# A change to a kernel

A Trainium2 kernel in raw Bass. Each change is traced through the code before it is run; then its result is given, and at the end why.

## The inputs

From the reference program:

~~~python
kernel_name = 'mk_macaron_d4_jaxref_r8_278f67'
~~~

The reference program's inputs, by name, type and shape:

~~~text
L0_attn_x: float32 [1, 2048, 128]
L0_attn_Wq: float32 [128, 1024]
L0_attn_Wk: float32 [128, 256]
L0_attn_Wv: float32 [128, 256]
L0_attn_Wconv: float32 [1536, 4]
L0_attn_Wa: float32 [128, 16]
L0_attn_Walpha: float32 [128, 16]
L0_attn_Wb: float32 [128, 4]
L0_attn_A_log: float32 [16]
L0_attn_dt_bias: float32 [16]
L0_attn_norm_w: float32 [64]
L0_attn_Wo: float32 [1024, 128]
L0_ffn_router_w: float32 [8, 128]
L0_ffn_router_b: float32 [8]
L0_ffn_expert_w: float32 [8, 128, 128]
L0_ffn_expert_b: float32 [8, 128]
L1_attn_W_in: float32 [128, 384]
L1_attn_b_in: float32 [384]
L1_attn_W_out: float32 [128, 128]
L1_attn_b_out: float32 [128]
L1_ffn_rw1: float32 [128, 128]
L1_ffn_rb1: float32 [128]
L1_ffn_rw2: float32 [128, 8]
L1_ffn_rb2: float32 [8]
L1_ffn_we1: float32 [8, 128, 512]
L1_ffn_be1: float32 [8, 512]
L1_ffn_we2: float32 [8, 512, 128]
L1_ffn_be2: float32 [8, 128]
L2_attn_guidance_trajectories: float32 [64, 128]
L2_ffn_router_gate: float32 [8, 128]
L2_ffn_w_gate: float32 [8, 512, 128]
L2_ffn_router_up: float32 [8, 128]
L2_ffn_w_up: float32 [8, 512, 128]
L2_ffn_router_down: float32 [8, 512]
L2_ffn_w_down: float32 [8, 128, 512]
L3_attn_a: float32 [128]
L3_attn_b: float32 [128]
L3_attn_w_out: float32 [128, 128]
L3_attn_b_out: float32 [128]
L3_ffn_router_w: float32 [128, 16]
L3_ffn_wg_r: float32 [16, 128, 32]
L3_ffn_wu_r: float32 [16, 128, 32]
L3_ffn_wd_r: float32 [16, 32, 128]
L3_ffn_wg_s: float32 [2, 128, 64]
L3_ffn_wu_s: float32 [2, 128, 64]
L3_ffn_wd_s: float32 [2, 64, 128]
~~~

## The kernel

This version passes the check below. Parts that the changes do not touch are left out, as marked.

~~~python
import numpy as np
import concourse.bass as bass
from concourse import mybir
from contextlib import ExitStack
F32 = mybir.dt.float32
BF16 = mybir.dt.bfloat16
ACT = mybir.ActivationFunctionType
ALU = mybir.AluOpType
AX = mybir.AxisListType
P = 128
D = 128
T = 2048
TB = 512
NB = T // TB
# ... lines 15 to 20 left out
SLOT_TILES = 2 * TPB + EXPERTS - 1
# ... lines 22 to 25 left out
        self.sem, self.start = sem, LEAD
    def at(self, n):
        return n + (self.start + 1)
class Later:
    def __init__(self, counter, by):
        self.counter, self.by, self.sem = counter, by, counter.sem
    def at(self, n):
        return self.counter.at(n + self.by)
class Kit:
# ... lines 35 to 46 left out
        self.bank = [psum[:, b * TB:(b + 1) * TB] for b in range(8)]
        self.two_banks = [psum[:, b * TB:(b + 2) * TB] for b in (0, 2, 4, 6)]
        self.row_pair = [psum[:, b * TB:(b + 2) * TB] for b in (0, 6)]
    def sbuf(self, name, shape, dtype=F32):
        return self.stack.enter_context(self.nc.sbuf_tensor(name, shape, dtype))
# ... lines 52 to 72 left out
class Norm:
    def __init__(self, k, st, xn, ring=None, variance_bank=1, early=False, later=0, centre_bank=0, ln="ln", copied_later=0, apart=False):
        self.k, self.xn, self.ring, self.early, self.apart = k, xn, ring, early, apart
# ... lines 76 to 83 left out
        self.normed = Later(k.counter(ln + "_normed"), later)
# ... lines 85 to 114 left out
    def act_deviation(self, act, n):
        act.wait_ge(self.variance.sem, self.variance.at(n))
        act.activation(self.sd[:, :], self.bank1[:, 0:P], ACT.Sqrt,
                       bias=self.k.ln_eps[:, :]).then_inc(self.deviation.sem, 1)
# ... lines 119 to 135 left out
class Route:
    def __init__(self, k, st, name, experts, routers, topk, denominator, rows, bias=None, later=0, bank=1, by_dma=False):
        self.k, self.E, self.R, self.topk, self.denominator, self.bias = k, experts, routers, topk, denominator, bias
        self.rows, self.bank1 = rows, k.bank[bank]
        W = self.W = experts * routers
# ... lines 141 to 149 left out
        self.sum = st(name + "_sum", [P, 2, G])
# ... lines 151 to 153 left out
        self.parts = None if by_dma else k.parts[name]
# ... lines 155 to 160 left out
        for i, (router, tokens) in enumerate(layers):
# ... lines 162 to 240 left out
    def dve_weigh_one(self, dve, expo, chosen):
        W, total, comb, rest = self.W, self.sum[:, 1, :], self.comb[:, :, :], self.rest[:, :, :]
        parts = [self.parts[:, :, part * W:(part + 1) * W] for part in range(3)]
# ... lines 244 to 280 left out
    def __init__(self, k, bias, later=0):
        self.k, self.d, self.bias, self.bank1, self.logT = k, k.desk, bias, k.bank[1], k.logT["route"]
# ... lines 283 to 343 left out
        for part, sign in ((0, -0.5), (1, 0.5)):
# ... lines 345 to 393 left out
class LinearDispatch:
    def __init__(self, k, later=0, bank=1):
# ... lines 396 to 458 left out
        for part, sign in ((0, -0.5), (1, 0.5)):
# ... lines 460 to 505 left out
    def row(self, n, r, i, j):
        at = (i * TPB + j) * ROUTERS + r
# ... lines 508 to 518 left out
class LinearDesk:
    def __init__(self, k, region):
        E, G, W = EXPERTS, TPB * ROUTERS, ROUTERS * EXPERTS
# ... lines 522 to 534 left out
        self.row = s("row", [P, NB, 2 * G], mybir.dt.uint32)
# ... lines 536 to 549 left out
        self.row = t("row", [P, NB, 2 * TPB], mybir.dt.uint32)
        self.tokens = t("tokens", [P, 2, TPB, D])
class Leftover:
    def __init__(self, k, gather, mix, turn, add, added, passed):
        self.k, self.gather, self.mix, self.turn, self.add, self.added, self.passed = k, gather, mix, turn, add, added, passed
    def wait(self, eng):
        eng.wait_ge(self.added.sem, self.added.at(NB - 1))
class WideWeights:
# ... lines 558 to 560 left out
        self.row_of = {("wide_route", n): self.first_row + n for n in range(NB)}
        self.here = k.counter("spread")
    def keep(self, sp, route, name, n):
        row = self.row_of[name, n]
# ... lines 565 to 571 left out
    def bring_block(self, sp, n):
        if n > 0:
            self.wait_block(sp, n - 1)
        row = self.row_of["wide_route", n]
        rows = self.k.row_store[row:row + 1, :, :].rearrange("i (c g) t -> i g c t", g=4)
# ... lines 577 to 579 left out
class Ahead:
    def __init__(self, k, st, stage, w, loaded, xn=None, banks=(1,), later=NB, norm_later=NB, centre_bank=0, bank=1, copied_later=0,
# ... lines 582 to 586 left out
        self.xn = k.xn if xn is None else xn
        self.token_bank = k.bank[token_bank]
        self.norm = Norm(k, st, self.xn, variance_bank=banks[0], later=norm_later, early=(stage in ("A1", "L1", "L2")),
                         centre_bank=centre_bank, copied_later=copied_later)
        self.second = Norm(k, st, self.xn, variance_bank=banks[1], later=norm_later, centre_bank=centre_bank if apart is None else apart,
                           early=(stage in ("L1", "L2")), copied_later=copied_later, apart=apart is not None) if len(banks) > 1 else None
# ... lines 593 to 690 left out
        for rows in k.slot_rows + k.linear_rows[0] + k.linear_rows[1]:
# ... lines 692 to 697 left out
        rows, a, b = self.where[name]
# ... lines 699 to 702 left out
        for part in range(3):
# ... lines 704 to 756 left out
        xn = k.xn
        rows = k.rows
        scaled = st("scaled", [P, 3, TB])
        norm = Norm(k, st, xn, variance_bank=5)
# ... lines 761 to 919 left out
def sorted_silu_ffn(k, w, loads=(), begun=None, follows=None, leave=False):
    nc, C = k.nc, 4
    TILES, RING, LAST, AHEAD = SLOT_TILES, 6, NB * SLOT_TILES - 1, 2
    HIDDEN = (0, 3, 4)
    with ExitStack() as s:
        st = lambda name, shape, dt=F32: s.enter_context(nc.sbuf_tensor(k.fresh(name), shape, dt))
        xn, d = k.xn, k.desk
# ... lines 927 to 933 left out
        norm = Norm(k, st, xn, early=True, centre_bank=5)
# ... lines 935 to 940 left out
        pre, hid = k.counter("hidden_pre"), k.counter("hidden_done")
# ... lines 942 to 948 left out
        early, linear = ahead and ahead.stage == "A1", ahead and ahead.stage == "L2"
# ... lines 950 to 1169 left out
        def _(act):
            def prepare(n, step):
# ... lines 1172 to 1175 left out
                elif step == "hidden":
                    act.wait_ge(r_pre.sem, r_pre.at(n))
                    act.activation(router_hidden[:, :], k.bank[1][:, :], ACT.Silu, bias=w["rb1"]).then_inc(r_hid.sem, 1)
# ... lines 1179 to 1190 left out
            def hidden_of(g):
                act.wait_ge(pre.sem, pre.at(g))
                act.wait_ge(y_ready.sem, y_ready.at(g - 3))
                for c in range(C):
                    act.activation(hidden[:, g % 3, c, :], k.bank[HIDDEN[g % 3]][:, c * P:(c + 1) * P], ACT.Silu,
                                   bias=ring[g % RING][:, C * P + c:C * P + c + 1]).then_inc(hid.sem, 1)
# ... lines 1197 to 1309 left out
def sorted_linear_ffn(k, w, loads=(), begun=None, follows=None, left=None):
    nc, C, HALVES, RING = k.nc, 4, 2 * TPB, 6
    TILES = ROUTERS * SLOT_TILES
# ... lines 1313 to 1315 left out
    with ExitStack() as s:
        st = lambda name, shape, dt=F32: s.enter_context(nc.sbuf_tensor(k.fresh(name), shape, dt))
        xn, d = k.xn, k.linear_desk
# ... lines 1319 to 1322 left out
        norm = Norm(k, st, xn, early=True, apart=True)
# ... lines 1324 to 1327 left out
        made, evicted = k.counter("lin_made"), k.counter("lin_evicted")
# ... lines 1329 to 1398 left out
        def _(pool):
            def at_tile(n, m):
                pool.wait_ge(made.sem, made.at(n * TILES + m))
# ... lines 1402 to 1408 left out
            def gather(n, when):
                step = 0
                for j, r in ((j, r) for j in range(TPB) for r in range(ROUTERS)):
# ... lines 1412 to 1417 left out
                    for i in range(2):
                        when(step)
                        step += 1
                        pool.indirect_dma_start(back[:, j % 2, 2 * r + i, :], None, k.linear_y[r][n % 2][:, :],
                                                route.row(n, r, i, j)).then_inc(gathered[j % 2].sem, 16)
# ... lines 1423 to 1436 left out
        def _(pe):
# ... lines 1438 to 1452 left out
            def expand(n, m):
# ... lines 1454 to 1465 left out
                pe.matmul(k.bank[bank_of(n, m)][:, :], turned[:, q % 2, t % 4, :],
                          w["up" if r else "gate"][:, bass.ds(experts[r][t] * TB, TB)], start=True, stop=True).then_inc(made.sem, 1)
# ... lines 1468 to 1499 left out
            def route_block(n, step):
                if n == NB:
                    return
                if step == 0:
                    pe.wait_ge(norm.normed.sem, norm.normed.at(n))
# ... lines 1505 to 1540 left out
            def down(n, q):
# ... lines 1542 to 1552 left out
                else:
                    into = [m for m in range(TILES) if bank_of(n + 1, m) == bank]
                    if into:
                        pe.wait_ge(evicted.sem, evicted.at((n + 1) * TILES + into[-1]))
# ... lines 1557 to 1560 left out
            def down_logits(n):
                if n == NB - 2 and ahead:
                    pe.wait_ge(ahead.second.normed.sem, ahead.second.normed.at(1))
# ... lines 1564 to 1611 left out
        def _(act):
# ... lines 1613 to 1617 left out
            def evict(n, m):
                i = n * TILES + m
                act.wait_ge(made.sem, made.at(i))
# ... lines 1621 to 1806 left out
def shared_routed_ffn(k, w, loads=(), begun=None, follows=None):
    nc, C = k.nc, 4
    C1 = C + 1
    with ExitStack() as s:
        st = lambda name, shape, dt=F32: s.enter_context(nc.sbuf_tensor(k.fresh(name), shape, dt))
        local = Carve(k.wide_tiles)
        xn = k.xn
# ... lines 1814 to 1816 left out
        norm = Norm(k, st, xn, variance_bank=7)
# ... lines 1818 to 1834 left out
        def normed(i, step):
# ... lines 1836 to 1847 left out
        def _(pe):
            def logits(n):
                pe.wait_ge(norm.normed.sem, norm.normed.at(n))
# ... lines 1851 to 1982 left out
        norm = Norm(k, st, driven, variance_bank=5)
# ... lines 1984 to 2059 left out
def window_attention(k, w, follows=None):
    nc, G, NT = k.nc, 64, T // P
    V = P + G
    with ExitStack() as s:
        st = Carve(k.big_upper)
        xn = st("xn", [P, NT, V])
        parts = st("parts", [P, NT, V + 1])
# ... lines 2067 to 2089 left out
        def two_banks(b, at=0):
# ... lines 2091 to 2093 left out
        def of(t, b):
# ... lines 2095 to 2185 left out
        def _(act):
# ... lines 2187 to 2189 left out
            def deviate(b):
# ... lines 2191 to 2195 left out
                act.activation(of(rstd, b), of(var, b), ACT.Sqrt, scale=1.0 / D, bias=k.ln_eps[:, :]).then_inc(deviation.sem, 1)
            def magnitude(b):
# ... lines 2198 to 2202 left out
                act.activation(of(mag, b), of(mag_sq, b), ACT.Sqrt).then_inc(mag_ready.sem, 1)
# ... lines 2204 to 2225 left out
            act.activation(parts[:, :, V:V + 1].rearrange("p t o -> p (t o)"), mag[:, :], ACT.Tanh, scale=2.0).then_inc(weight_ready.sem, 1)
# ... lines 2227 to 2245 left out
        def _(dve):
# ... lines 2247 to 2267 left out
            def keep_parts(b):
                dve.wait_ge(diffed.sem, diffed.at(b))
                dve.tensor_copy(parts[:, b * TPB:(b + 1) * TPB, 0:V], two_banks(b, 2)[:, :, 0:V]).then_inc(parts_ready.sem, 1)
            def values(b):
                for t in range(TPB):
                    i = tile(b, t)
                    dve.tensor_scalar(parts[:, i, 0:P], parts[:, i, 0:P], weight[:, i:i + 1], None, ALU.mult)
                dve.wait_ge(exped.sem, exped.at(b))
                dve.reciprocal(of(total, b), of(total, b))
                dve.drain()
                dve.scalar_tensor_tensor(of(blend, b), of(total, b), 0.4, parts[:, b * TPB:(b + 1) * TPB, V], ALU.mult, ALU.mult)
                dve.drain()
                for t in range(TPB):
                    i = tile(b, t)
                    last = dve.tensor_scalar(parts[:, i, P:V], parts[:, i, P:V], blend[:, i:i + 1], None, ALU.mult)
                last.then_inc(values_ready.sem, 1)
            def invert_sums(b):
# ... lines 2285 to 2287 left out
                dve.reciprocal(of(wsum, b), of(wsum, b)).then_inc(sum_ready.sem, 1)
# ... lines 2289 to 2336 left out
def softmax_attention(k, w, scratch, follows=None):
    nc = k.nc
    HEADS, HD, GH = 16, 8, 4
    GROUPS, KT, QB = HEADS // GH, T // P, NB
    STEPS = GROUPS * QB
    SCALE = HD ** -0.5
# ... lines 2343 to 2348 stand in the diff
    q_parts, k_parts, row_parts, inverse_rows = scratch
    with ExitStack() as s:
        st = lambda name, shape, dt=F32: s.enter_context(nc.sbuf_tensor(k.fresh(name), shape, dt))
        xn = k.xn[:, :]
        q_ops = k.big_low[:, 0:8192].bitcast(BF16).rearrange("p (b q h t) -> p b q h t", b=2, q=QB, h=GH)
        group_cols = KT * GH * 32
        as_group = lambda t: t.rearrange("p (t h m) -> p t h m", h=GH, m=32)
        v_group = [as_group(xn), as_group(k.big_low[:, 8192:8192 + group_cols])]
        k_ops = st("k_ops", [P, 2, GH, T], BF16)
        row_k = [k.big_tail[:, b * (T // 2):(b + 1) * (T // 2)].bitcast(BF16) for b in range(2)]
        row_q = [k.first[:, b * (T // 2):(b + 1) * (T // 2)].bitcast(BF16) for b in range(2)]
        v_all = [t[:, :].bitcast(F32).rearrange("p (t c) -> p t c", c=P) for t in (k.rows, k.down_rows)]
        row_of = ((row_k[0], 0), (row_q[0], 1))
# ... lines 2362 to 2368 stand in the diff
        highest = low("highest", [P, 2, GH * TPB, 4])
        neg_max = low("neg_max", [P, GH * TPB])
        max_rest = low("max_rest", [P, GH * TPB])
        max_parts = low("max_parts", [P, P], BF16)
        max_rows = low("max_rows", [3 * GH * TPB, P], BF16)
# ... lines 2374 to 2381 stand in the diff
                 "ones_made", "inverse_kept",
                 "neg_made", "row_pre", "row_out", "row_made", "queries_loaded", "sums_packed")
        (pre, out, split, v_pre, v_out, v_ready, max_loaded, row_scores, row_max, max_split,
         max_turned, max_out, scores, expd, summed, sums_out, sums_dealt, inverted, inverse_back, normalised, y_ready,
         x_done, ones_made, inverse_kept, neg_made, row_pre, row_out, row_made, queries_loaded, packed) = (k.counter(x) for x in names)
        kept, loaded, rows_loaded = ([k.counter(f"{x}_{b}") for b in range(2)] for x in ("qk_kept", "operands_loaded", "rows_loaded"))
        def dma(counter, n):
            return n * 16 + counter.start
# ... lines 2390 to 2397 stand in the diff
        RING_OF = TILES_OF + 1
        TURN_SLOT = GH * (TURN_AT + 1)
        def ring_at(i, m):
            return i * RING_OF + m + (1 if m >= TURN_SLOT and i + 1 < STEPS else 0)
        def ring_bank(at):
            return k.bank[2 + at % 3]
        def wait_ring(eng, at):
# ... lines 2405 to 2410 left out
            else:
                eng.wait_ge(expd.sem, expd.at(i * TILES_OF + slot - (1 if slot > TURN_SLOT and i + 1 < STEPS else 0)))
        ahead = follows(k, Carve(k.big_low[:, 0:8 * TB]), later=0, banks=(1, 6), apart=6, token_bank=0, copied_later=NB) if follows else None
        def load_row_queries(eng, g):
            for h in range(GH):
                for qp in range(2):
                    for kp in range(2):
                        at = 32 * h + 16 * qp + 8 * kp
                        eng.dma_start(row_q[g % 2][at:at + 8, :], row_parts[qp, :, g * GH + h, :]).then_inc(rows_loaded[g % 2].sem, 16)
        with nc.Block() as block:
            @block.sync
            def _(sp):
                def store_parts(n, j):
                    sp.wait_ge(split.sem, split.at(2 * n + j))
                    for part in range(3):
                        src = parts[:, n % 2, j, part, :]
                        if j == 0:
                            sp.dma_start(q_parts[part, :, n, :, :].rearrange("d h t -> h d t"), src).then_inc(kept[n % 2].sem, 16)
# ... lines 2429 to 2431 left out
                        else:
                            sp.dma_start(k_parts[part, :, :, n * TB:(n + 1) * TB].rearrange("d h t -> h d t"),
                                         src).then_inc(kept[n % 2].sem, 16)
                def load_row_keys(g):
                    if g > 1:
                        sp.wait_ge(row_scores.sem, row_scores.at(PAIRS_OF * (g - 1) * QB - 1))
                    for h in range(GH):
                        for qp in range(2):
                            at = 32 * h + 16 * qp
# ... lines 2441 to 2446 stand in the diff
                    for qp in parts:
                        r = qp * 3 * HD
# ... lines 2449 to 2451 left out
                        sp.dma_start(k_ops[r:r + 3 * HD, g % 2, :, :].rearrange("d h t -> d (h t)"),
                                     k_parts[:, :, heads, :].rearrange("k d h t -> (k d) (h t)")).then_inc(loaded[g % 2].sem, 16)
                def load_first_keys(n):
                    sp.wait_ge(kept[n % 2].sem, dma(kept[n % 2], (n // 2 + 1) * STORES))
                    if n == 0:
                        sp.wait_ge(ones_made.sem, ones_made.at(0))
# ... lines 2458 to 2473 left out
                def deal_sums(i):
# ... lines 2475 to 2477 left out
                    sp.dma_start(inverse[:, :], sums[HD:P:32, i % 2, :]).then_inc(sums_dealt.sem, 16)
# ... lines 2479 to 2487 left out
                def pack_sums(i):
                    g, qb = divmod(i, QB)
                    sp.wait_ge(normalised.sem, normalised.at(i))
                    for h in range(GH):
                        at = HD * (g * GH + h)
                        sp.dma_start(attn[at:at + HD, qb * TB:(qb + 1) * TB], sums[32 * h:32 * h + HD, i % 2, :]).then_inc(packed.sem, 16)
# ... lines 2494 to 2516 left out
            def _(pool):
                def split_operand(n, j):
                    pool.wait_ge(out.sem, out.at(2 * n + j))
                    part = lambda p: parts[:, n % 2, j, p, :]
# ... lines 2521 to 2526 left out
                def split_max(i):
                    n = GH * TPB
                    pool.wait_ge(neg_made.sem, neg_made.at(i))
# ... lines 2530 to 2539 left out
                def values(g):
                    if g > 1:
                        pool.wait_ge(summed.sem, summed.at((g - 1) * QB * KT - 1))
                    bias = w["v_bias"][:, g * 32:(g + 1) * 32].rearrange("p (h d) -> p h d", d=HD)
                    for half in range(2):
                        at = slice(half * KT // 2, (half + 1) * KT // 2)
                        last = pool.tensor_tensor(v_group[g % 2][:, at, :, 0:HD],
                                                  v_all[half][:, :, g * 32:(g + 1) * 32].rearrange("p t (h d) -> p t h d", d=HD),
                                                  bias.unsqueeze(1).to_broadcast([P, KT // 2, GH, HD]), ALU.add)
                    last.then_inc(v_ready.sem, 1)
# ... lines 2550 to 2558 stand in the diff
                for n in range(NB):
                    for j in range(2):
# ... lines 2561 to 2565 left out
                for g in range(2):
                    pool.memset(v_group[g][:, :, :, HD:HD + 1], 1.0)
                pool.drain()
# ... lines 2569 to 2574 stand in the diff
                        values(i // QB + 1)
                    if i > 0:
                        normalise(i - 1)
                    if i + 1 < STEPS:
                        split_max(i + 1)
                if ahead:
# ... lines 2581 to 2604 stand in the diff
                                           start=True, stop=True)
                        mm.then_inc(v_pre.sem, 1)
                def row_pair(m):
                    i, hp, qt, kb = pair_at(m)
                    g = i // QB
# ... lines 2610 to 2616 stand in the diff
                        pe.wait_ge(rows_loaded[g % 2].sem, dma(rows_loaded[g % 2], ROW_OPERANDS * ((g + 1) // 2)))
                    if m > 1:
                        pe.wait_ge(row_max.sem, row_max.at(m - 2))
                    for h in (2 * hp, 2 * hp + 1):
                        rows = slice(32 * h, 32 * h + 32)
                        at = i % QB * TB + qt * P
                        mm = pe.matmul(k.row_pair[hp][:, (h % 2) * TB:(h % 2 + 1) * TB], row_q[g % 2][rows, at:at + P],
                                       row_k[g % 2][rows, kb * TB:(kb + 1) * TB], start=True, stop=True)
                    mm.then_inc(row_scores.sem, 1)
                def turn_max(i):
                    pe.wait_ge(max_split.sem, max_split.at(i))
                    if i == 0:
                        pe.wait_ge(row_max.sem, row_max.at(PAIRS_OF - 1))
                        into = k.bank[6]
                    else:
                        at = (i - 1) * RING_OF + TURN_SLOT
                        wait_ring(pe, at)
                        into = ring_bank(at)
                    pe.transpose(into[:, 0:P // 2].bitcast(BF16), max_parts[:, :],
                                 k.ident_bf[:, :]).then_inc(max_turned.sem, 1)
                def score(i, m):
                    g, kt, h = i // QB, m // GH, m % GH
# ... lines 2639 to 2649 left out
                def sum_values(i, kt):
                    g = i // QB
                    pe.wait_ge(expd.sem, expd.at(i * TILES_OF + (kt * GH + GH - 1)))
# ... lines 2653 to 2659 left out
                def turn_last():
                    pe.wait_ge(sums_out.sem, sums_out.at(STEPS - 1))
# ... lines 2662 to 2664 left out
                    pe.wait_ge(inverted.sem, inverted.at(STEPS - 1))
# ... lines 2666 to 2674 left out
                def project_last():
                    others = (GROUPS - 1) * GH * HD
                    pe.wait_ge(packed.sem, dma(packed, GH * (STEPS - 1)))
                    pe.wait_ge(x_done.sem, x_done.at(QB - 2))
                    pe.matmul(k.bank[7][:, :], w["out"][0:others, 0:D], attn[0:others, (QB - 1) * TB:T], start=True, stop=False)
                    turn_last()
# ... lines 2681 to 2701 stand in the diff
                for i in range(STEPS):
# ... lines 2703 to 2709 stand in the diff
                                pe.wait_ge(x_done.sem, x_done.at(i - 1 - FIRST_PROJECTED))
                                row_pair(pair - 1)
                            if i > 0 or kt > 0:
                                sum_values(i if kt > 0 else i - 1, (kt - 1) % KT)
                        if h < GH - 1:
                            continue
                        if i == STEPS - 1 and ahead:
                            if kt == 0:
                                pe.wait_ge(row_max.sem, row_max.at(PAIRS_OF * STEPS - 1))
# ... lines 2719 to 2725 left out
                            elif kt == 4:
                                ahead.second.pe_spread(pe, 1)
                            elif kt == 5:
                                ahead.pe(pe, "tokens")
                        if kt == TURN_AT and i + 1 < STEPS:
                            turn_max(i + 1)
                        if more:
                            row_pair(pair)
# ... lines 2734 to 2755 stand in the diff
                        if n > 1:
                            act.wait_ge(kept[n % 2].sem, dma(kept[n % 2], STORES * (n // 2)))
                        act.activation(parts[:, n % 2, j, 0, :], made[:, :], ACT.Identity,
                                       bias=w["qk_bias"][:, j:j + 1]).then_inc(out.sem, 1)
                    else:
                        act.wait_ge(v_pre.sem, v_pre.at(n))
                        act.activation(v_all[n // 2][:, n % 2 * TPB:(n % 2 + 1) * TPB, :].rearrange("p t c -> p (t c)"), made[:, :],
                                       ACT.Copy).then_inc(v_out.sem, 1)
# ... lines 2764 to 2770 left out
                def exponential(i, m):
                    kt, h = m // GH, m % GH
                    act.wait_ge(scores.sem, scores.at(i * TILES_OF + m))
                    if h == 0 and (i > 0 or kt > 1):
                        act.wait_ge(summed.sem, summed.at(i * KT + kt - 2))
                    act.activation(probs[:, kt % 2, h, :], ring_bank(ring_at(i, m))[:, :], ACT.Exp, scale=SCALE).then_inc(expd.sem, 1)
                def copy_sums(i):
                    act.wait_ge(summed.sem, summed.at(i * KT + (KT - 1)))
                    if i > 0:
# ... lines 2780 to 2789 stand in the diff
                        exponential(i, m)
                        if m == 2 and i > 0:
                            copy_sums(i - 1)
                        if m == TURN_AT * GH + 3 and i + 1 < STEPS:
                            max_rows_out(i + 1)
                        if i == STEPS - 1 and ahead and m % GH == GH - 1:
# ... lines 2796 to 2798 left out
                            elif m // GH == 2:
                                ahead.second.act_deviation(act, 1)
                            elif m // GH == 5:
                                ahead.act(act, "tokens")
                copy_sums(STEPS - 1)
                act.wait_ge(max_turned.sem, max_turned.at(STEPS + 1))
# ... lines 2805 to 2815 stand in the diff
                    into = highest[:, i % 2, :, kb:kb + 1].rearrange("p (h q) o -> p h (q o)", q=TPB)[:, 2 * hp:2 * hp + 2, qt:qt + 1]
                    dve.tensor_reduce(into, k.row_pair[hp].rearrange("p (h t) -> p h t", h=2), AX.X, ALU.max).then_inc(row_max.sem, 1)
                    if m % PAIRS_OF == PAIRS_OF - 1:
                        dve.drain()
                        dve.wait_ge(max_split.sem, max_split.at(i - 1))
                        dve.tensor_reduce(neg_max[:, :], highest[:, i % 2, :, :], AX.X, ALU.max,
                                          negate=True).then_inc(neg_made.sem, 1)
# ... lines 2823 to 2825 left out
                def divide_last():
                    dve.wait_ge(max_turned.sem, max_turned.at(STEPS))
# ... lines 2828 to 2834 left out
                    xb = k.x[:, qb * TB:(qb + 1) * TB]
                    dve.scalar_tensor_tensor(xb, k.bank[7][:, :], w["out_bias"], xb, ALU.add, ALU.add).then_inc(x_done.sem, 1)
                row_operand(0, 0)
# ... lines 2838 to 2853 stand in the diff
                            row_highest(pair)
                        if i == STEPS - 1 and ahead:
                            ahead.dve(dve, {3: "invert", 4: "norm", 8: "choose", 10: "weigh", 11: "place"}.get(kt))
                            if kt == 3:
                                ahead.second.dve_invert(dve, 1)
                            elif kt == 4:
# ... lines 2860 to 2867 stand in the diff
                    ("queries_loaded", 9), ("operands_loaded_0", FIRST_OPERANDS + OPERANDS), ("operands_loaded_1", GROUPS // 2 * OPERANDS),
                    ("rows_loaded_0", ROW_OPERANDS), ("rows_loaded_1", GROUPS // 2 * ROW_OPERANDS), ("max_loaded", STEPS), ("sums_dealt", STEPS - 1), ("inverse_kept", STEPS - 1), ("inverse_back", GH * (STEPS - 1)),
                    ("sums_packed", GH * (STEPS - 1))):
        k.counters[name].start += 16 * n
    norm.passed()
    k.passed({"qk_pre": 2 * NB, "qk_out": 2 * NB, "qk_split": 2 * NB, "v_pre": NB, "v_out": NB, "v_ready": GROUPS,
# ... lines 2874 to 2880 stand in the diff
    gates = GateTables(k, w, by_head)
    tiles = ChunkTiles(k, scratch, by_head)
    project_and_convolve(k, w, scratch, gates, tiles)
    run_chunks(k, w, gates, tiles, follows)
class GateTables:
# ... lines 2886 to 2899 left out
    def of(self, i):
# ... lines 2901 to 2915 left out
    def act_logs(self, act, i):
# ... lines 2917 to 2925 left out
        act.activation(tmp, tmp, ACT.Ln, bias=self.w["one"]).then_inc(self.act_step.sem, 1)
# ... lines 2927 to 2958 left out
    def sp_keep(self, sp, i):
        sp.wait_ge(self.dve_step.sem, self.dve_step.at(3 * i + 2))
        for rows, t in zip(self.by_head, (self.since, self.steps)):
            sp.dma_start(rows[self.of(i), :, :].rearrange("c h t -> (c h) t"), t[:, i, :]).then_inc(self.rows_kept.sem, 16)
# ... lines 2963 to 2967 left out
class ChunkTiles:
    def __init__(self, k, scratch, by_head):
        G, R, HD, PAIRS = 4, 4, 64, 2
# ... lines 2971 to 3015 left out
def project_and_convolve(k, w, scratch, gates, tiles):
    nc = k.nc
    TILES, KTILE = 12, 8
    st = Carve(k.big_high[:, 0:TAPS_AT])
    ring = [st(f"xn{b}", [P, 3 + TB]) for b in range(2)]
    norm = Norm(k, st, None, ring=[xn[:, 3:] for xn in ring])
    pre = st("pre", [P, 2, 3 + TB])
# ... lines 3023 to 3030 left out
    made, copied, haloed, convolved, taps_ready = (
# ... lines 3032 to 3035 left out
    def item(n, j):
        return n * 8 + (j // 3 * 2 + j % 3)
# ... lines 3038 to 3040 left out
    with nc.Block() as block:
        @block.tensor
        def _(pe):
# ... lines 3044 to 3051 left out
            def block_of(n, nxt, prev):
                xn = ring[n % 2]
                pe.wait_ge(norm.normed.sem, norm.normed.at(n))
                for j in range(TILES):
                    if j % 3 < 2:
                        pe.wait_ge(copied.sem, copied.at(item(n, j) - 2))
                        pe.matmul(banks[j % 3][:, :], w["proj"][:, j, :], xn[:, 3:],
                                  start=True, stop=True).then_inc(made.sem, 1)
                    else:
# ... lines 3061 to 3067 left out
                        mm.then_inc(made.sem, 1)
# ... lines 3069 to 3086 left out
        def _(act):
            def copy(n, j):
# ... lines 3089 to 3091 left out
                act.wait_ge(made.sem, made.at(n * TILES + j))
                act.wait_ge(convolved.sem, convolved.at(item(n, j) - 2))
# ... lines 3094 to 3097 left out
            def finish(n, j):
                if j % 3 < 2:
                    act.wait_ge(convolved.sem, convolved.at(item(n, j)))
                    src = acc[:, j % 3, :]
                else:
                    act.wait_ge(made.sem, made.at(n * TILES + j))
# ... lines 3104 to 3128 left out
        def _(pool):
# ... lines 3130 to 3133 left out
            def block_of(n, nxt, prev):
                for j in range(TILES):
# ... lines 3136 to 3138 left out
                    pool.wait_ge(copied.sem, copied.at(item(n, j)))
                    pool.tensor_tensor(pre[:, s, 0:3], halo[:, j, 0:3], nought[:, 0:3], ALU.add)
                    pool.drain()
                    pool.tensor_tensor(halo[:, j, 0:3], pre[:, s, TB:TB + 3], nought[:, 0:3], ALU.add).then_inc(haloed.sem, 1)
# ... lines 3143 to 3155 left out
        def _(dve):
            def sums(n):
# ... lines 3158 to 3160 left out
            def block_of(n, nxt, prev):
                if not nxt:
                    gates.dve_begin(dve, 0)
                for j in range(TILES):
                    s = j % 3
                    if s < 2:
                        dve.wait_ge(haloed.sem, haloed.at(item(n, j)))
# ... lines 3168 to 3210 left out
def run_chunks(k, w, tables, tiles, follows):
    nc = k.nc
    G, R, HD, PAIRS = 4, 4, 64, 2
# ... lines 3214 to 3237 left out
    with ExitStack() as s:
# ... lines 3239 to 3263 left out
        def _(pe):
# ... lines 3265 to 3345 left out
            def chunk(c, b, nxt, prev):
# ... lines 3347 to 3360 left out
                if not nxt:
                    ahead.pe(pe, "spread")
                    pe.wait_ge(ahead.norm.normed.sem, ahead.norm.normed.at(0))
# ... lines 3364 to 3398 left out
        def _(act):
# ... lines 3400 to 3405 left out
            def o_copies(c, last=False):
                act.wait_ge(o_turned.sem, o_turned.at(c * 2 - 1))
                act.wait_ge(u_made.sem, u_made.at(c * 6 + 5))
                for half in (1, 0):
                    into = lambda t: t[:, :, :, half, :].rearrange("q p r f -> q (p r) f")
                    made = o_bank[half][:, :].rearrange("q (a f) -> q a f", f=HD)
                    if last:
                        act.activation(into(o_sq), made, ACT.Square)
                    act.activation(into(o), made, ACT.Copy).then_inc(o_out.sem, 1)
            def squares(c):
# ... lines 3416 to 3425 left out
                act.activation(o_var[:, :, :, :], o_sum[:, :, :, :], ACT.Sqrt, scale=1.0 / HD,
                               bias=var_eps[:, :]).then_inc(sd_ready.sem, 1)
# ... lines 3428 to 3674 left out
def pieces(**a):
# ... lines 3676 to 3682 left out
        for part in range(3):
# ... lines 3684 to 3689 left out
    out = {
# ... lines 3691 to 3693 left out
            "before": np.triu(np.full((P, P), 1 / P, f), 1), "tile_no": np.tile(np.arange(16, dtype=f)[None], (P, 1)),
# ... lines 3695 to 3745 left out
        "A1": {
# ... lines 3747 to 3751 left out
            "row_less": np.stack([np.tile(np.repeat(np.array(rest, f), 8), 4) for rest in ((0, -1, 0, -1), (0, 0, -1, -1))], 1),
# ... lines 3753 to 3774 left out
    where, at = {}, 0
# ... lines 3776 to 3780 left out
        rows, a, b = where[name]
# ... lines 3782 to 3796 left out
def build(nc, dram, where, x_in, x_out, stages=STAGES):
    with ExitStack() as stack:
# ... lines 3799 to 3804 left out
        resident.update(A0=first[:, 0:width["A0"]], L3=first[:, 0:width["L3"]],
                        A3=first[:, width["L3"]:width["L3"] + width["A3"]],
                        A1=second[:, 0:width["A1"]], A2=second[:, 0:width["A2"]])
# ... lines 3808 to 3814 left out
        k.big_low = big[:, 0:12500]
# ... lines 3816 to 3822 left out
        k.big_mid = big[:, 16768:21504]
        k.probs = k.sbuf("probs", [P, 8 * TB])
        k.x = k.sbuf("x", [P, T])
        k.xn = k.sbuf("xn", [P, T])
        k.centre, k.mean, k.ident, k.ln_eps, k.before, k.tile_no = (
            piece("const", n) for n in ("centre", "mean", "ident", "ln_eps", "before", "tile_no"))
# ... lines 3829 to 3840 left out
        k.rows = k.sbuf("rows", [P, T], BF16)
# ... lines 3842 to 3851 left out
        k.parts = {n: k.sbuf(n + "_parts", [P, TPB, P], BF16) for n in ("route",)}
# ... lines 3853 to 3863 left out
        with nc.Block() as block:
            @block.sync
            def _(sp):
# ... lines 3867 to 3869 left out
                sp.dma_start(k.x[:, TB:T], x_in[:, TB:T]).then_inc(x_here, 16)
# ... lines 3871 to 3916 left out
        def next_one(name):
            def made(kit, st, **more):
# ... lines 3919 to 3962 left out
~~~

## The check

Each version is built for the chip and then run in the instruction-level simulator with its race detector on. The run must end, and the outputs must be finite and agree with the reference within bounds. A version can fail by a data race, a semaphore race, a deadlock, NaN or inf, wrong values, a read of memory that it has not written, or a refusal by the build. The simulator fills memory that was never written with NaN and refuses most reads of bytes that still belong to an earlier tile. The race detector takes semaphore waits and drains, with what follows from them, as order. Queue order serves between TensorE's matmuls and transposes, except in the row-tile case below; on another engine it does not order a compute instruction's write after an earlier compute instruction's read, whatever the distance. It also counts as data races, when nothing orders them, two engines on one PSUM bank and 32-partition quadrant, reads included; two matmuls from different row tiles of one tiling mode into one bank and quadrant; and two Pool instructions in which different Q7 cores both read or both write the same 16 partitions, the cores being counted from each operand's start partition. A wait on an engine's compute instruction covers its earlier compute instructions. Most reads of SBUF or PSUM bytes last written under another tensor's name are refused, padding included.

## Change 1, to the kernel above

~~~diff
--- before.py
+++ after.py
@@ -2343,6 +2343,13 @@
     TILES_OF = KT * GH
     PAIRS_OF = 2 * GH * TPB
     AHEAD = PAIRS_OF + 8
+    BEGUN, MORE_AT = PAIRS_OF + 3, (1, 4, 7, 10, 12)
+    ITEM_AT = {0: ("row", 1, 0), 1: ("v", 0, 0), 2: ("qk", 1, 0), 5: ("row", 2, 0), 6: ("qk", 1, 1), 8: ("v", 1, 0), 9: ("qk", 2, 0),
+               11: ("row", 3, 0), 12: ("qk", 2, 1), 14: ("v", 2, 0), 15: ("qk", 3, 0), 17: ("v", 3, 0), 18: ("qk", 3, 1),
+               20: ("row", 1, 1), 22: ("row", 2, 1), 24: ("row", 3, 1)}
+    ITEMS = [("row", 0, 0), ("row", 0, 1), ("qk", 0, 0), ("qk", 0, 1), *ITEM_AT.values()]
+    ROW_ITEMS = [(n, j) for kind, n, j in ITEMS if kind == "row"]
+    KEYS_AT = {2: 1, 9: 2, 16: 3}
     M_ROW = 72
     OPERANDS, ROW_OPERANDS, STORES = 12, 24, 8
     FIRST_OPERANDS = 3 * NB + 9
@@ -2362,7 +2369,7 @@
         early = Carve(k.probs[:, :])
         norm = Norm(k, early, xn, early=True)
         parts = early("qk_parts", [P, 2, 2, 3, TB], BF16)
-        row_high = [early("row_high_k", [P, TB], BF16)]
+        row_high = [early("row_high_0", [P, TB], BF16)]
         whole = k.big_low[:, 8192:8192 + 4 * TB].rearrange("p (a t) -> p a t", a=4)
         probs = k.probs[:, :].rearrange("p (b h t) -> p b h t", b=2, h=GH)
         low = Carve(k.big_low[:, 8192 + group_cols:12500])
@@ -2374,8 +2381,9 @@
         sums = low("sums", [P, 2, TB])
         inverse = low("inverse", [P, GH * TB // P])
         by_sum = low("by_sum", [P, TB])
-        row_high.append(low("row_high_q", [P, TB], BF16))
-        row_whole = [sums[:, 0, :], sums[:, 1, :]]
+        row_high.append(low("row_high_1", [P, TB], BF16))
+        row_high.append(k.big_mid[:, T + TB:T + TB + TB // 2].bitcast(BF16))
+        row_whole = [sums[:, 0, :], sums[:, 1, :], k.big_mid[:, T:T + TB]]
         names = ("qk_pre", "qk_out", "qk_split", "v_pre", "v_out", "v_ready",
                  "max_loaded", "row_scores", "row_max", "max_split", "max_turned", "max_out", "scores", "exponentials",
                  "summed", "sums_out", "sums_dealt", "sums_inverted", "inverse_back", "normalised", "y_ready", "x_done",
@@ -2390,8 +2398,14 @@
         def pair_at(m):
             i, hp = m // PAIRS_OF, m % 2
             return (i, hp, m // 2 % 4, m // 8) if i == 0 else (i, hp, m % PAIRS_OF // 8, m // 2 % 4)
+        def pairs_before(i, kt):
+            if i == 0:
+                return BEGUN + 2 * kt + sum(1 for at in MORE_AT if at < kt)
+            return min(AHEAD + PAIRS_OF * i + 2 * kt, PAIRS_OF * STEPS)
         def last_pair_before(i, kt):
-            return min(AHEAD + PAIRS_OF * i + 2 * kt, PAIRS_OF * STEPS) - 1
+            return pairs_before(i, kt) - 1
+        def item_bank(kind, n, j):
+            return k.bank[2 + ITEMS.index((kind, n, j)) % 4]
         TURN_AT, PROJECT_AT, LAST = 13, 10, (STEPS - 1) % 2
         FIRST_PROJECTED = STEPS - QB
         attn = k.big_mid[:, 0:T]
@@ -2441,6 +2455,8 @@
                             sp.dma_start(row_k[g % 2][at:at + 16, :], k_parts[0:2, :, g * GH + h, :].rearrange("k d t -> (k d) t")
                                          ).then_inc(rows_loaded[g % 2].sem, 16)
                 def load_operands(g, parts):
+                    if g == 1 and 0 in parts:
+                        sp.wait_ge(ones_made.sem, ones_made.at(1))
                     if g > 1:
                         sp.wait_ge(scores.sem, scores.at(TILES_OF * (g - 1) * QB - 1))
                     heads = slice(g * GH, (g + 1) * GH)
@@ -2550,9 +2566,11 @@
                 def normalise(i):
                     pool.wait_ge(inverse_back.sem, dma(inverse_back, GH * (i + 1)))
                     pool.tensor_tensor(sums[:, i % 2, :], sums[:, i % 2, :], by_sum[:, :], ALU.mult).then_inc(normalised.sem, 1)
-                pool.memset(k_ops[64:P, :, :, :].bitcast(F32), BF16_ONES)
-                pool.memset(k.big_low[64:P, 0:8192], 0.0)
-                pool.drain()
+                def fill_operands(b):
+                    pool.memset(k_ops[64:P, b, :, :].bitcast(F32), BF16_ONES)
+                    pool.memset(k.big_low[64:P, b * 4096:(b + 1) * 4096], 0.0)
+                    pool.drain()
+                fill_operands(0)
                 pool.memset(max_parts[:, :], 0.0)
                 pool.memset(by_sum[:, :], 1.0)
                 pool.drain().then_inc(ones_made.sem, 1)
@@ -2569,6 +2587,8 @@
                 pool.wait_ge(v_out.sem, v_out.at(NB - 1))
                 values(0)
                 split_max(0)
+                fill_operands(1)
+                pool.drain().then_inc(ones_made.sem, 1)
                 values(1)
                 for i in range(STEPS):
                     if i % QB == 0 and i > 0 and i // QB + 1 < GROUPS:
@@ -2581,24 +2601,23 @@
                     ahead.pool(pool)
             @block.tensor
             def _(pe):
-                def item(n, which):
-                    at = 5 * n + which
+                def item(kind, n, j):
+                    at = ITEMS.index((kind, n, j))
                     if at > 3:
-                        drained = (at - 4) // 5, (at - 4) % 5
-                        if drained[1] < 2:
-                            pe.wait_ge(row_out.sem, row_out.at(2 * drained[0] + drained[1]))
-                        elif drained[1] < 4:
-                            pe.wait_ge(out.sem, out.at(2 * drained[0] + drained[1] - 2))
+                        was, of, part = ITEMS[at - 4]
+                        if was == "row":
+                            pe.wait_ge(row_out.sem, row_out.at(ROW_ITEMS.index((of, part))))
+                        elif was == "qk":
+                            pe.wait_ge(out.sem, out.at(2 * of + part))
                         else:
-                            pe.wait_ge(v_out.sem, v_out.at(drained[0]))
-                    if which == 0:
-                        pe.wait_ge(norm.normed.sem, norm.normed.at(n))
-                    into = k.bank[2 + at % 4]
+                            pe.wait_ge(v_out.sem, v_out.at(of))
+                    pe.wait_ge(norm.normed.sem, norm.normed.at(n))
+                    into = item_bank(kind, n, j)
                     tokens = xn[:, n * TB:(n + 1) * TB]
-                    if which < 2:
-                        pe.matmul(into[:, :], w["row_k" if which == 0 else "row_q"], tokens, start=True, stop=True).then_inc(row_pre.sem, 1)
-                    elif which < 4:
-                        pe.matmul(into[:, :], w["qk"][:, which - 2, :], tokens, start=True, stop=True).then_inc(pre.sem, 1)
+                    if kind == "row":
+                        pe.matmul(into[:, :], w["row_q" if j else "row_k"], tokens, start=True, stop=True).then_inc(row_pre.sem, 1)
+                    elif kind == "qk":
+                        pe.matmul(into[:, :], w["qk"][:, j, :], tokens, start=True, stop=True).then_inc(pre.sem, 1)
                     else:
                         for t in range(TPB):
                             mm = pe.matmul(into[:, t * P:(t + 1) * P], xn[:, n * TB + t * P:n * TB + (t + 1) * P], w["v"],
@@ -2610,7 +2629,7 @@
                     if m == 0:
                         pe.wait_ge(norm.normed.sem, norm.normed.at(NB - 1))
                     if m < PAIRS_OF and m % 8 == 0:
-                        pe.wait_ge(row_made.sem, row_made.at(max(2 * kb, 1)))
+                        pe.wait_ge(row_made.sem, row_made.at(max(ROW_ITEMS.index((kb, 0)), 1)))
                     elif m == PAIRS_OF:
                         pe.wait_ge(row_made.sem, row_made.at(2 * NB - 1))
                     elif m % (PAIRS_OF * QB) == 0:
@@ -2681,21 +2700,18 @@
                     pe.wait_ge(sums_out.sem, sums_out.at(STEPS))
                     pe.matmul(k.bank[7][:, :], w["out"][:, D:2 * D], sums[:, LAST, :], start=False, stop=True).then_inc(y_ready.sem, 1)
                 norm.pe_centre(pe, NB - 1)
-                item(0, 0)
-                item(0, 1)
+                item("row", 0, 0)
+                item("row", 0, 1)
                 norm.pe_variance(pe, NB - 1)
-                item(0, 2)
-                item(0, 3)
+                item("qk", 0, 0)
+                item("qk", 0, 1)
                 norm.pe_spread(pe, NB - 1)
-                for at in range(4, 7):
-                    item(at // 5, at % 5)
                 for m in range(PAIRS_OF):
                     row_pair(m)
-                    at = 7 + m // 2
-                    if m % 2 == 1 and at < 5 * NB:
-                        item(at // 5, at % 5)
+                    if m in ITEM_AT:
+                        item(*ITEM_AT[m])
                 turn_max(0)
-                for m in range(PAIRS_OF, AHEAD):
+                for m in range(PAIRS_OF, BEGUN):
                     if m == PAIRS_OF + 1:
                         pe.wait_ge(max_out.sem, max_out.at(0))
                     row_pair(m)
@@ -2703,7 +2719,7 @@
                     for m in range(TILES_OF):
                         kt, h = m // GH, m % GH
                         score(i, m)
-                        pair = AHEAD + PAIRS_OF * i + 2 * kt
+                        pair, pair_end = pairs_before(i, kt), pairs_before(i, kt + 1)
                         more = pair < PAIRS_OF * STEPS
                         if h == 2:
                             if kt == PROJECT_AT + 1 and more and i > FIRST_PROJECTED:
@@ -2734,22 +2750,22 @@
                         if kt == PROJECT_AT and i > FIRST_PROJECTED:
                             project(i - 1, last_pair_before(i, kt))
                         elif more:
-                            row_pair(pair + 1)
+                            for later in range(pair + 1, pair_end):
+                                row_pair(later)
                 sum_values(STEPS - 1, KT - 1)
                 project_last()
             @block.scalar
             def _(act):
-                def item(n, which):
-                    made = k.bank[2 + (5 * n + which) % 4]
-                    if which < 2:
-                        at = 2 * n + which
+                def item(kind, n, j):
+                    made = item_bank(kind, n, j)
+                    if kind == "row":
+                        at = ROW_ITEMS.index((n, j))
                         act.wait_ge(row_pre.sem, row_pre.at(at))
-                        act.wait_ge(row_made.sem, row_made.at(at - 2))
-                        bias = w["row_bias"][:, which:which + 1]
-                        act.activation(row_whole[which], made[:, :], ACT.Identity, bias=bias)
-                        act.activation(row_high[which][:, :], made[:, :], ACT.Identity, bias=bias).then_inc(row_out.sem, 1)
-                    elif which < 4:
-                        j = which - 2
+                        act.wait_ge(row_made.sem, row_made.at(at - 3))
+                        bias = w["row_bias"][:, j:j + 1]
+                        act.activation(row_whole[at % 3], made[:, :], ACT.Identity, bias=bias)
+                        act.activation(row_high[at % 3][:, :], made[:, :], ACT.Identity, bias=bias).then_inc(row_out.sem, 1)
+                    elif kind == "qk":
                         act.wait_ge(pre.sem, pre.at(2 * n + j))
                         act.wait_ge(split.sem, split.at(2 * n + j - 2))
                         act.activation(whole[:, j, :], made[:, :], ACT.Identity, bias=w["qk_bias"][:, j:j + 1])
@@ -2780,10 +2796,11 @@
                         act.wait_ge(packed.sem, dma(packed, GH * i))
                     act.activation(sums[:, i % 2, :], k.bank[5][:, :], ACT.Copy).then_inc(sums_out.sem, 1)
                 norm.act_square(act, NB - 1)
-                for at in range(5 * NB):
-                    if at == 2:
-                        norm.act_deviation(act, NB - 1)
-                    item(at // 5, at % 5)
+                item("row", 0, 0)
+                item("row", 0, 1)
+                norm.act_deviation(act, NB - 1)
+                for of in ITEMS[2:]:
+                    item(*of)
                 max_rows_out(0)
                 for i in range(STEPS):
                     for m in range(TILES_OF):
@@ -2805,11 +2822,12 @@
                 act.activation(sums[:, LAST, :], k.bank[3][:, :], ACT.Copy).then_inc(sums_out.sem, 1)
             @block.vector
             def _(dve):
-                def row_operand(n, which):
-                    rows, less = row_of[which]
-                    dve.wait_ge(row_out.sem, row_out.at(2 * n + which))
-                    dve.scalar_tensor_tensor(rows[:, n * TB:(n + 1) * TB], row_high[which][:, :], w["row_less"][:, less:less + 1],
-                                             row_whole[which], ALU.mult, ALU.add).then_inc(row_made.sem, 1)
+                def row_operand(n, j):
+                    rows, less = row_of[j]
+                    at = ROW_ITEMS.index((n, j))
+                    dve.wait_ge(row_out.sem, row_out.at(at))
+                    dve.scalar_tensor_tensor(rows[:, n * TB:(n + 1) * TB], row_high[at % 3][:, :], w["row_less"][:, less:less + 1],
+                                             row_whole[at % 3], ALU.mult, ALU.add).then_inc(row_made.sem, 1)
                 def row_highest(m):
                     i, hp, qt, kb = pair_at(m)
                     dve.wait_ge(row_scores.sem, row_scores.at(m))
@@ -2838,16 +2856,16 @@
                 row_operand(0, 1)
                 norm.dve_invert(dve, NB - 1)
                 norm.dve_norm(dve, NB - 1)
-                row_operand(1, 0)
-                row_operand(1, 1)
-                for m in range(AHEAD):
+                for m in range(BEGUN):
                     row_highest(m)
-                    at = 7 + m // 2
-                    if m % 2 == 1 and at < 5 * NB and at % 5 < 2:
-                        row_operand(at // 5, at % 5)
+                    if m in KEYS_AT:
+                        row_operand(KEYS_AT[m], 0)
+                    if m == PAIRS_OF - 1:
+                        for n in range(1, NB):
+                            row_operand(n, 1)
                 for i in range(STEPS):
                     for kt in range(KT):
-                        pair = AHEAD + PAIRS_OF * i + 2 * kt
+                        pair, pair_end = pairs_before(i, kt), pairs_before(i, kt + 1)
                         if kt == 4 and i > 0:
                             invert(i - 1)
                         if pair < PAIRS_OF * STEPS:
@@ -2860,8 +2878,8 @@
                                 ahead.second.dve_norm(dve, 1)
                         if kt == PROJECT_AT and i > FIRST_PROJECTED:
                             add_to_x(i - 1 - FIRST_PROJECTED)
-                        if pair < PAIRS_OF * STEPS:
-                            row_highest(pair + 1)
+                        for later in range(pair + 1, pair_end):
+                            row_highest(later)
                 divide_last()
                 add_to_x(QB - 1)
     for name, n in (*((f"qk_kept_{b}", NB // 2 * STORES) for b in range(2)),
@@ -2874,7 +2892,7 @@
               "row_scores": STEPS * PAIRS_OF, "row_max": STEPS * PAIRS_OF, "max_split": STEPS, "max_turned": STEPS + 2,
               "max_out": STEPS, "scores": STEPS * TILES_OF, "exponentials": STEPS * TILES_OF, "summed": STEPS * KT,
               "sums_out": STEPS + 1, "sums_inverted": STEPS, "normalised": STEPS - 1, "y_ready": QB, "x_done": QB,
-              "ones_made": 1, "neg_made": STEPS, "row_pre": 2 * NB, "row_out": 2 * NB, "row_made": 2 * NB})
+              "ones_made": 2, "neg_made": STEPS, "row_pre": 2 * NB, "row_out": 2 * NB, "row_made": 2 * NB})
 CH = 128
 NCH = T // CH
 def gated_kernel_attention(k, w, scratch, by_head, follows):
~~~

### Trace

1. The diff, hunk by hunk.
- Constants: `BEGUN = PAIRS_OF + 3`, `ITEM_AT`, `ITEMS`, `ROW_ITEMS` and `KEYS_AT` set a new order for the projections.
- A third `row_high`/`row_whole` buffer is taken from `k.big_mid[:, T:T+TB+TB//2]`.
- `pairs_before` and `item_bank` are new.
- `load_operands` waits on `ones_made.at(1)` for g == 1.
- Pool: `fill_operands(b)` splits the memsets of `k_ops` and `big_low`; half 1 moves behind `split_max(0)`.
- PE, ACT and DVE: items follow `ITEMS`, and `row_operand` follows `ROW_ITEMS`.
- Row-pair loops run to `pair_end`; `ones_made` counts 2.

2. Sizes. GH = TPB = 4, so PAIRS_OF = 32, AHEAD = 40, BEGUN = 35, STEPS = 16. `ITEMS` by index: 0 row00, 1 row01, 2 qk00, 3 qk01, 4 row10, 5 v0, 6 qk10, 7 row20, 8 qk11, 9 v1, 10 qk20, 11 row30, 12 qk21, 13 v2, 14 qk30, 15 v3, 16 qk31, 17 row11, 18 row21, 19 row31. `ROW_ITEMS` is (0,0),(0,1),(1,0),(2,0),(3,0),(1,1),(2,1),(3,1).

3. Do the pair counts meet? `pairs_before(0,0)` = 35, `(0,2)` = 40, `(0,16)` = 35+32+5 = 72, and `(1,0)` = 40+32 = 72. For i = 14, kt = 11 covers 510 and 511, with end 512. Both PE and DVE use the same function, so every pair is issued once on each. `turn_max(1)` at kt 13 needs pair 63, and `pairs_before(0,13)` = 66. No deadlock there.

4. Does `row_made` order match? DVE makes (0,0),(0,1), then at m = 2, 9, 16 the keys of blocks 1, 2, 3, then at m = 31 the three queries. PE at m = 8 waits index 2, at 16 index 3, at 24 index 4, and at 32 `row_made.at(2 * NB - 1)`, index 7. ACT row index 7 waits `row_made.at(4)`, made at m = 16. Each producer lies ahead of its waiter.

5. Are PSUM banks 2 to 5 free when `score` begins? The last four items, 16 to 19, occupy banks 2, 3, 4, 5. `row_pair(32)`, issued before the first score, waits for `row_made` index 7; that follows `row_out` 7, hence all ACT reads. The unseen part of `wait_ring` is not needed for this.

6. Buffers in threes: row index 3 reuses buffer 0 after `row_made.at(0)`, through `act.wait_ge(row_made.sem, row_made.at(at - 3))`. Index 7 uses `sums[:, 1, :]`; `copy_sums` writes it after `summed`, which is behind PE's wait on `row_made` 7. Ordered likewise is `row_high_0` in `probs` against `exponential`. The new `big_mid` columns 2048 to 2815 lie inside its 4736 and outside `attn`; their other users are not printed.

7. `fill_operands(1)` covers `big_low` 4096:8192, which is exactly q_ops b = 1. The g = 1 load waits `ones_made.at(1)`. Pool reaches that increment after `split_max(0)`, which needs `neg_made` 0 from the first 32 pairs; no printed part of those pairs needs a g = 1 load. The call order of `load_operands` is left out.

8. Who reads `xn`, and until when? `v_group = [as_group(xn), ...]`, with 16*4*32 = 2048 columns, so group 0 of the values covers all of `xn`. Pool writes it in `pool.memset(v_group[g][:, :, :, HD:HD + 1], 1.0)` and in `values(0)`, the latter after `pool.wait_ge(v_out.sem, v_out.at(NB - 1))`. In the old order v3 was item 19, the last reader of `xn`, so `v_out` 3 covered every reading matmul.

9. In the new order v3 is item 15, issued behind pair 17. Items 17, 18 and 19 (`("row", 1, 1)`, `("row", 2, 1)`, `("row", 3, 1)`) come at m = 20, 22, 24 and read `tokens = xn[:, n * TB:(n + 1) * TB]` for n = 1, 2, 3. `v_out` 3 is raised by ACT after item 15; it says nothing of PE's items 17 to 19. qk31, item 16, is also before them, so Pool's `split_operand(3, 1)` wait on `out` gives no cover either.

10. Does anything else hold Pool back? Pool's next wait on the pairs is `neg_made` in `split_max(0)`, and that stands after `values(0)`. Lines 2561 to 2565 before the memset are left out and untouched by the diff; a wait on `row_pre` or `row_made` 7 there would close this, but none is printed, and in the old order waiting for the v items was enough. Engines run independently and meet only at semaphores, as the Trainium skill's architecture page says. So Pool's writes of `xn` and PE's three reads have no printed order: a data race, and possibly wrong query rows.

11. A second place: what stands before `fill_operands(1)`? `split_max(0)` splits `neg_max` on all 128 partitions, presumably from start 0, so cores 4 to 7 write partitions 64 to 127. `pool.memset(k_ops[64:P, b, :, :]...)` starts at 64, so by the check's count cores 0 to 3 write the same partitions. The GPSIMD page of the Trainium skill says consecutive Pool instructions are no barrier between cores. `fill_operands` drains only at its end. The end of `split_max` is unseen; unless it drains after its last write, this too is a race. The first use, `fill_operands(0)`, has its drain before `memset(max_parts)`.

12. Operands: the memset slices keep partition start 64, and the ACT writes to bf16 and fp32 SBUF are legal. The counter total 2 agrees with two increments.

13. Weighing. Pair counts, row order, banks and the three buffers hold. The likeliest first failure is the unordered access to `xn`: group-0 values written after v3 while the row-query items still read it. The Pool core overlap at `fill_operands(1)` is a second possible race of the same class. Only unseen lines could close either. The forecast is a data race.

Verdict before the run: it fails with a data race (chance of passing: 17 in 100).

### Result

The version failed with a data race.

~~~text
RaceCondition: Single-core race (core 0)
WRITE(xn) without proper synchronization with prior op READ(xn) which is PE instruction #2886, but this WRITE is only synchronized with PE instructions through #2881.
Prior Instruction I-9966 :  PE Matmult wait:S[ln_normed]>=22 out=[dt.float32@psum_set+1536:[[4096, 128], [1, 512]]] in=[dt.float32@xn_set+512:[[2048, 128], [1, 512]], dt.float32@w_gates_or_A1_or_A2_set+386:[[1031, 128], [1, 128]]] start_tensor_calc=True stop_tensor_calc=True tile_size=(128, 128) tile_position=(0, 0)  update:S[row_pre_or_lin_down_made]++1
Current Instruction I-9541 :  PL Memset wait:S[v_pre_or_lin_shifted]>=8 out=[dt.float32@xn_set:[[2048, 128], [1, 2048]]] mode=Const constant=0 
~~~

## Trying a fix

Steps 8 and 9 found it: PE #2886 is item 17, reading `xn` from column 512; Pool's cover ends at #2881, item 16. Before Pool overwrites `xn` it needs `row_pre` index 7; the last `split_operand` is the nearest printed place. Step 11's core overlap gets a drain.

~~~diff
--- before.py
+++ after.py
@@ -2533,4 +2533,6 @@
             def _(pool):
                 def split_operand(n, j):
+                    if n == NB - 1 and j == 1:
+                        pool.wait_ge(row_pre.sem, row_pre.at(2 * NB - 1))
                     pool.wait_ge(out.sem, out.at(2 * n + j))
                     part = lambda p: parts[:, n % 2, j, p, :]
@@ -2588,4 +2590,5 @@
                 values(0)
                 split_max(0)
+                pool.drain()
                 fill_operands(1)
                 pool.drain().then_inc(ones_made.sem, 1)
~~~

`row_pre` index 7 comes from item 19, the last reader of `xn`, and no printed wait on its path needs `split_operand(3, 1)`, so no deadlock should follow. The drain parts the full-partition writes from those that start at partition 64. Left over are users of the new `big_mid` columns and the order of the loads for group 1, both unprinted. A pass is likelier than not. Chance of passing: 68 in 100.

The patched version passed the check.

The run confirms that the reported race is gone, with the new order of the items kept; it was not on a chip. The `row_pre` wait cures it but adds more order than needed: `split_operand(3, 1)`, which does not touch `xn`, also waits for item 19, an overlap given up. The patch rests on the reported memset, which is in left-out lines, standing behind `split_operand(3, 1)`; the cover through item 16, which its wait on `out` gives, and the pass agree with that. The drain was not tested alone, and the forecast's "full-partition writes" guess at the left-out end of `split_max`, so its need is not proven.

## Why change 1 failed

A wait on an engine's compute instruction covers that instruction and the engine's earlier compute instructions, as the check states, and nothing issued later. Before the change the v item of the last block was PE's last reader of `xn`, so Pool's `v_pre` wait covered every read. The Trainium skill's architecture page calls unsynchronised concurrent access a real hazard, so a chip could compute query rows from zeros (not run).

The trace in hindsight. The forecast of a data race was right. Steps 8 and 9 decided it, and both hold: v3 as item 15, with three query items still reading `xn`, and `split_operand(3, 1)` giving no cover.

The writes named in steps 8 and 10, the memset of 1.0 and `values(0)`, are later than the one reported: a zero memset in left-out lines that waits on `v_pre`. The overwritten buffer and its missing order are the same. Step 10 rested on those lines, and the result settles that they hold no wait closing the gap.

Step 11 rested on the unseen end of `split_max`. The failing run stopped at `xn`, and the patched version has a drain ahead of `fill_operands(1)`, so neither run shows whether there was a second race. The pass does bear out the places that the trace left open, among them the new `big_mid` columns and the order of the group-1 loads, as far as the check sees.

To carry over. When items on one engine are reordered, take each wait that once stood for "all reads of this buffer are done" and check that its item is still issued after every other reader, or that another wait orders the readers issued later before the overwrite.
